# A change to a kernel

A Trainium2 kernel in raw Bass. Each change is traced through the code before it is run; then its result is given, and at the end why.

## The inputs

From the reference program:

~~~python
kernel_name = 'mk_macaron_d2_jaxref_r8_0b451f'
~~~

The reference program's inputs, by name, type and shape:

~~~text
L0_attn_x: float32 [4, 1024, 128]
L0_attn_w_qkv: float32 [384, 128]
L0_attn_b_qkv: float32 [384]
L0_attn_w_proj: float32 [128, 128]
L0_attn_b_proj: float32 [128]
L0_ffn_router_w: float32 [8, 128]
L0_ffn_w_gate: float32 [8, 256, 128]
L0_ffn_w_up: float32 [8, 256, 128]
L0_ffn_w_down: float32 [8, 128, 256]
L1_attn_Wq: float32 [16, 128, 8]
L1_attn_Wk: float32 [16, 128, 8]
L1_attn_Wv: float32 [16, 128, 8]
L1_attn_gn_weight: float32 [128]
L1_attn_gn_bias: float32 [128]
L1_attn_Wout: float32 [128, 128]
L1_ffn_w_gate: float32 [352, 128]
L1_ffn_w_up: float32 [352, 128]
L1_ffn_w_down: float32 [128, 352]
~~~

## The kernel

This version passes the check below. Parts that the changes do not touch are left out, as marked.

~~~python
import concourse.bass as bass
from concourse import mybir
from contextlib import ExitStack
F32 = mybir.dt.float32
F32R = mybir.dt.float32r
BF16 = mybir.dt.bfloat16
I32 = mybir.dt.int32
ALU = mybir.AluOpType
ACT = mybir.ActivationFunctionType
AX = mybir.AxisListType
P = 128
BATCH, SEQ, C = 4, 1024, 128
TOKENS = BATCH * SEQ
TILES = TOKENS // P
GT = 4
GROUPS = TILES // GT
GW = GT * P
BANK = 512
# ... lines 19 to 23 left out
HEADS, HD = 16, 8
BT = SEQ // P
ATT_SCALE = HD ** -0.5
PARTS = 3
JH = 4
HG = HEADS // JH
AG = BATCH * HG
SLOTS = 3
STRIP, STRIPS = 64, 2
TERMS = ((0, 3), (1, 2), (2, 1))
STRIP_ROWS = 6 * HD
INNER, FB = 352, 16
NB_C, NB_I = C // FB, INNER // FB
CHUNKS = [(lo, min(P, INNER - lo)) for lo in range(0, INNER, P)]
GU_TILES = -(-2 * INNER // P)
# ... lines 39 to 48 left out
        ins.then_inc(self.sem, 1)
def stage_sems(ctx, nc, name, sems):
    return {s: ctx.enter_context(nc.semaphore(f"{name}_{s}")) for s in sems.split()}
def macaron(nc, a, out):
    ctx = ExitStack()
    with ctx:
        def sb(name, shape, dt=F32):
            return ctx.enter_context(nc.sbuf_tensor(name, shape, dt))
        x = sb("x", [P, TILES, C])
        stats = sb("stats", [P, TILES, 6])
        mean = sb("mean", [P, TILES])
        rstd = sb("rstd", [P, TILES])
        ln_a, ln_b, ln_c = (sb(f"ln_{k}", [P, GT]) for k in "abc")
        ln_half, ln_minus, ln_perc, ln_eps = (sb(f"ln_{k}", [P, GT]) for k in ("half", "minus", "perc", "eps"))
        minus_half = sb("minus_half", [P, TILES])
        neg_magic = sb("neg_magic", [P, 1])
        ident = sb("ident", [P, P])
        xn = sb("xn", [P, 2, GW])
        PS = ctx.enter_context(nc.psum_tensor("PS", [P, 8 * BANK], F32))
        def bank(n, count=1):
            return PS[:, n * BANK:(n + count) * BANK]
        wg_hi = sb("wg_hi", [P, EXPERTS * FFN], F32R)
        wg_lo = sb("wg_lo", [P, EXPERTS * FFN], F32R)
        wu_hi = sb("wu_hi", [P, EXPERTS * FFN], F32R)
        wu_lo = sb("wu_lo", [P, EXPERTS * FFN], F32R)
        wd = sb("wd", [P, EXPERTS * FCH, C])
        wr = sb("wr", [P, EXPERTS])
        rank = sb("rank", [P, TILES, EXPERTS])
        xT_hi = sb("xT_hi", [P, 2 * GW], F32R)
        xT_lo = sb("xT_lo", [P, 2 * GW], F32R)
        plane = sb("plane", [P, TOKENS])
        xT, V = plane, plane[:, :].rearrange("p (t c) -> p t c", c=C)
        scores = sb("scores", [P, TILES, EXPERTS])
        gates = sb("gates", [P, TILES, EXPERTS])
        size, factor, below, first, second, masked = (
            sb(f"r_{k}", [P, TILES, EXPERTS]) for k in ("size", "factor", "below", "first", "second", "masked"))
        kept, shifted = (sb(f"r_{k}", [P, 2, TILES, EXPERTS]) for k in ("kept", "shifted"))
        top = sb("r_top", [P, TILES])
        largest, mult = (sb(f"r_{k}", [P, 2, TILES]) for k in ("largest", "mult"))
        shared = sb("shared", [P, 4096])
        sg = shared[:, 0:1024].rearrange("p (n w) -> p n w", n=2)
        h = shared[:, 1024:3072].rearrange("p (n w) -> p n w", n=4)
        xTf = shared[:, 3072:4096].rearrange("p (n w) -> p n w", n=2)
        parts = shared[:, 0:3072].bitcast(BF16).rearrange("p (u i k w) -> p u i k w", u=2, i=PARTS, k=2)
        OC = shared
        probs = sb("probs", [P, 2, JH, GW])
        wg_raw, wu_raw = (probs[:, k, :, :].rearrange("p j w -> p (j w)") for k in range(2))
        qkf = probs[:, 0, :, :].rearrange("p (u k) w -> p u k w", u=2)
        rest = probs[:, 1, :, :].rearrange("p (u k) w -> p u k w", u=2)
        wqkv = sb("wqkv", [P, 3 * C])
        wproj = sb("wproj", [P, C])
        b_qk = sb("b_qk", [P, 2])
        b_v = sb("b_v", [P, C])
        b_proj = sb("b_proj", [P, C])
        ident_b = sb("ident_b", [P, P], BF16)
        QS, ROOM = SLOTS * 2 * STRIPS * SEQ, 20480
        qk_all = sb("qk_all", [P, ROOM], BF16)
        qs = qk_all[:, 0:QS].rearrange("p (s k j w) -> p s k j w", s=SLOTS, k=2, j=STRIPS)
        Vg = sb("Vg", [P, 2, BT, JH, 32])
        SC = sb("SC", [P, 2, SEQ])
        compact_sums = sb("compact_sums", [P, HEADS * SEQ // P])
        OTs = sb("OTs", [P, SEQ])
        neg = sb("neg", [P, JH * BT])
        neg_half = [sb(f"neg_half{h}", [P, 2, STRIPS, STRIPS * BT]) for h in range(2)]
        neg_r = sb("neg_r", [P, 2, JH * BT])
        neg_p = sb("neg_p", [P, PARTS, JH * BT], BF16)
        negT = sb("negT", [PARTS * JH * BT, P], BF16)
        space = qk_all[:, :].bitcast(F32)
        taken = [0]
        def carve(n):
            taken[0] += n
            assert taken[0] <= ROOM // 2
            return space[:, taken[0] - n:taken[0]]
        wguT = sb("wguT", [P, 2 * INNER])
        wdT = sb("wdT", [P, len(CHUNKS), C])
        HW = GT * INNER
        fxn, xq, xqT, tcode, tstep = (carve(GW) for _ in range(5))
        hraw, ft1, ft2, hq = (carve(HW) for _ in range(4))
        hcode, hstep = ft1, ft2
        hqT = carve(len(CHUNKS) * GW).rearrange("p (c w) -> p c w", c=len(CHUNKS))
# ... lines 129 to 135 stand in the diff
        rxn, rxT, qd, kd = (carve(2 * P).rearrange("p (u w) -> p u w", u=2) for _ in range(4))
        pj = carve(8 * P).rearrange("p (u w) -> p u w", u=2)
        kT, vs = pj[:, :, P:2 * P], pj[:, :, 3 * P:4 * P]
        qm, vm = (carve(2 * JH * P).rearrange("p (u j w) -> p u j w", u=2, j=JH) for _ in range(2))
        rtmp, state = carve(P), carve(P)
        ro, cn = carve(2 * SEQ), carve(SEQ)
        rst = carve(12).rearrange("p (a k) -> p a k", k=3)
        moments, gm, gvar, grstd = carve(2), carve(4), carve(1), carve(1)
        pd = shared[:, 0:HG * JH * P].rearrange("p (g j l) -> p g j l", g=HG, j=JH)
        kconst = probs[:, :, :, :].rearrange("p a j w -> p (a j w)")
        at = [0]
        def const(n):
            at[0] += n
            return kconst[:, at[0] - n:at[0]]
        k_decay, k_row, k_col = const(HEADS * P), const(JH), const(JH * C).rearrange("p (j c) -> p j c", j=JH)
        k_qd, k_kd, k_blk, k_avg, k_g128 = const(P), const(C), const(C), const(C), const(1)
        wret = sb("wret", [P, 3 * C])
        wout = sb("wout", [P, C])
        gn = sb("gn", [P, 2])
        ld = stage_sems(ctx, nc, "ld", "fp4 ret wret x_first x_rest w wd small ident half att ones ident_b whi wlo stored")
        ln = stage_sems(ctx, nc, "ln", "stats link rstd")
        moe = {n: stage_sems(ctx, nc, f"moe{n}", "xn xT_ps xT hi lo logit_ps logits shifted exped gates gu silu0 silu h y x_acc")
               for n in (0, 2)}
        att = stage_sems(ctx, nc, "att", "xn xT_ps xTf qk_ps qkf_half qkv qkf rest1 part2 parts V to_dram0 to_dram1 strips filled read neg_step "
                    "neg_p neg_rows scoredT exped pad Vg pv evac moved sums inverse spread moved_last rec on proj biased added neg")
        fw = stage_sems(ctx, nc, "fw", "zero q t_ps t")
        ffn = stage_sems(ctx, nc, "ffn", "link centred xn t_exp t_step t_code xq xT_ps xT gu silu0 silu h "
                    "h_exp h_step h_code hq hT_ps hT y added")
        ret = stage_sems(ctx, nc, "ret", "step xn xT_ps xT proj pj masked vm scoreT decayed state o_ps o update moments "
                    "averaged gvar grstd cn y added")
        dve_step = ctx.enter_context(nc.semaphore("dve_step"))
        sums = nc.dram_tensor("sums", (BATCH, HEADS, SEQ), F32, kind="Internal").ap()
        inverse = nc.dram_tensor("inverse", (BATCH, HEADS, SEQ), F32, kind="Internal").ap()
        split = nc.dram_tensor("split", (2, PARTS, BATCH, C, SEQ), BF16, kind="Internal").ap()
        block = ctx.enter_context(nc.Block())
        E_LAST = GROUPS * EXPERTS
        def wait(eng, sem, value):
            if not isinstance(value, int) or value > 0:
                eng.wait_ge(sem, value)
        def more(g, ahead=1):
            return not isinstance(g, int) or g + ahead < GROUPS
        def later(g, first):
            return not isinstance(g, int) or g >= first
        def rolled(eng, turn):
            turn(0, 0)
            turn(1, 1)
            with eng.Fori(2, GROUPS - 3, 2) as g0:
                turn(g0, 0)
                turn(g0 + 1, 1)
            turn(GROUPS - 2, 0)
            turn(GROUPS - 1, 1)
        def ln_stats(dve, g):
            for j in range(GT):
                last = dve.bn_stats(stats[:, g * GT + j, :], x[:, g * GT + j, :])
            last.then_inc(ln["stats"], 1)
        LN_LINKS = 6
        def ln_finish(pool, n, g):
            link = Chain(pool, ln["link"])
            link.turn((n * GROUPS + g) * LN_LINKS)
            st = stats[:, bass.ds(g * GT, GT), :]
            tt = pool.tensor_tensor
            pool.wait_ge(ln["stats"], n * GROUPS + g + 1)
            tt(ln_a[:, :], st[:, :, 1], st[:, :, 4], ALU.add)
            tt(ln_b[:, :], st[:, :, 1], st[:, :, 4], ALU.subtract)
            link(tt(ln_c[:, :], st[:, :, 2], st[:, :, 5], ALU.add))
            tt(mean[:, bass.ds(g * GT, GT)], ln_a[:, :], (ln_minus if n in (3, 5) else ln_half)[:, :], ALU.mult)
            link(tt(ln_b[:, :], ln_b[:, :], ln_half[:, :], ALU.mult))
            link(tt(ln_c[:, :], ln_c[:, :], ln_perc[:, :], ALU.mult))
            link(tt(ln_b[:, :], ln_b[:, :], ln_b[:, :], ALU.mult))
            link(tt(ln_c[:, :], ln_c[:, :], ln_eps[:, :], ALU.add))
            link(tt(ln_c[:, :], ln_c[:, :], ln_b[:, :], ALU.add))
            last = tt(rstd[:, bass.ds(g * GT, GT)], ln_c[:, :], minus_half[:, 0:GT], ALU.pow)
            last.then_inc(ln["rstd"], 1)
            pool.wait_ge(ln["rstd"], n * GROUPS + g + 1)
        def normalise(dve, dst, n, g, done):
            t = g * GT
            dve.wait_ge(ln["rstd"], n * GROUPS + g + 1)
            for j in range(GT):
                last = dve.tensor_scalar(dst[:, j * P:(j + 1) * P], x[:, t + j, :], mean[:, bass.ds(t + j, 1)],
                                         rstd[:, bass.ds(t + j, 1)], ALU.subtract, ALU.mult)
# ... lines 216 to 224 left out
        def moe_transposes(pe, n, g, b):
            s = moe[n]
            pe.wait_ge(s["xn"], g + 1)
            wait(pe, s["xT"], g)
            for j in range(GT):
                last = pe.transpose(bank(b)[:, j * P:(j + 1) * P], xn[:, g % 2, j * P:(j + 1) * P], ident[:, :])
            last.then_inc(s["xT_ps"], 1)
        def moe_copy(act, n, g, b):
            act.wait_ge(moe[n]["xT_ps"], g + 1)
            act.activation(xT[:, g * GW:(g + 1) * GW], bank(b), ACT.Copy).then_inc(moe[n]["xT"], 1)
        def moe_logits(pe, n, g, b):
            s = moe[n]
            pe.wait_ge(s["xT"], g + 1)
            wait(pe, s["logits"], g)
            for j in range(GT):
                t = g * GT + j
                last = pe.matmul(bank(b)[:, j * EXPERTS:(j + 1) * EXPERTS], xT[:, t * P:(t + 1) * P], wr[:, :],
# ... lines 242 to 248 left out
        def moe_high(act, n, g):
            s = moe[n]
            act.wait_ge(s["xT"], g + 1)
            act.activation(xT_hi[:, bass.ds(g % 2 * GW, GW)], xT[:, bass.ds(g * GW, GW)], ACT.Copy).then_inc(s["hi"], 1)
        def moe_low(pool, n, g):
            s = moe[n]
            pool.wait_ge(s["hi"], g + 1)
            pool.tensor_tensor(xT_lo[:, bass.ds(g % 2 * GW, GW)], xT[:, bass.ds(g * GW, GW)],
# ... lines 257 to 261 left out
        def route(dve, chain, n, part, done):
# ... lines 263 to 267 left out
            S, G, A, F, D, O1, O2, M = (v[:, t, :] for v in (scores, gates, size, factor, below, first, second, masked))
# ... lines 269 to 274 left out
            yield
# ... lines 276 to 279 left out
            yield
# ... lines 281 to 283 left out
            yield
            chain(dve.tensor_tensor(O1, R, b(tops), ALU.is_equal))
            chain(dve.tensor_scalar(M, O1, -1.0, 1.0, ALU.mult, ALU.add))
            yield
            chain(dve.tensor_tensor(M, M, S, ALU.mult))
            chain(dve.scalar_tensor_tensor(M, O1, MASKED, M, ALU.mult, ALU.add))
            yield
            chain(dve.tensor_reduce(m[1], M, AX.X, ALU.max))
            dve.tensor_tensor(X[1], M, b(m[1]), ALU.subtract).then_inc(s["shifted"], 1)
            yield
# ... lines 294 to 296 left out
            yield
            chain.mark(dve.scalar_tensor_tensor(K[1], F, JITTER, D, ALU.mult, ALU.is_ge))
            chain(dve.tensor_tensor(O2, O2, R, ALU.mult))
            yield
            chain(dve.tensor_reduce(tops, O2, AX.X, ALU.max))
            chain(dve.tensor_tensor(O2, R, b(tops), ALU.is_equal))
            yield
# ... lines 304 to 307 left out
            yield
# ... lines 309 to 311 left out
            yield
# ... lines 313 to 315 left out
            yield
# ... lines 317 to 319 left out
            yield
        def moe_pe(pe, n):
            s = moe[n]
            def gate_up(g, e, ready):
                for f in range(FCH):
                    w = slice((e * FCH + f) * P, (e * FCH + f + 1) * P)
                    if ready is not None:
                        pe.wait_ge(s["h"], ready + f)
                    for lhs_hi, lhs_lo, b in ((wg_hi, wg_lo, f), (wu_hi, wu_lo, 2 + f)):
                        hi, lo = (t[:, bass.ds(g % 2 * GW, GW)] for t in (xT_hi, xT_lo))
                        pe.matmul(bank(b), lhs_hi[:, w], hi, start=True, stop=False)
                        pe.matmul(bank(b), lhs_hi[:, w], lo, start=False, stop=False)
                        last = pe.matmul(bank(b), lhs_lo[:, w], hi, start=False, stop=True)
                    last.then_inc(s["gu"], 1)
# ... lines 334 to 343 left out
            def first_group():
                left = None
                for e in range(EXPERTS):
                    if e + 1 < EXPERTS:
                        if n == 0 and (e + 1) % 2 == 0:
                            pe.wait_ge(ld["wlo"], e + 3)
                        gate_up(0, e + 1, FCH * e + 1)
                    else:
                        pe.wait_ge(s["lo"], 2)
                        gate_up(1, 0, FCH * e + 1)
# ... lines 354 to 371 left out
                    if n == 2 and e == 2:
                        pe.wait_ge(s["xT"], FRONTS[2][2][0] + 1)
                        att_project(pe, GROUPS - 1, 6)
            def group(g, last_group):
                for e in range(EXPERTS):
                    q = g * EXPERTS + e + 1
                    if e + 1 < EXPERTS:
                        gate_up(g, e + 1, FCH * (q - 1) + 1)
                    elif not last_group:
                        pe.wait_ge(s["lo"], g + 2)
                        gate_up(g + 1, 0, FCH * (q - 1) + 1)
# ... lines 383 to 392 left out
            gate_up(0, 0, None)
# ... lines 394 to 397 left out
        def moe_act(act, n):
            s = moe[n]
            def group(g, last_group):
                for e in range(EXPERTS):
                    q = g * EXPERTS + e
                    for f in range(FCH):
                        act.wait_ge(s["gu"], FCH * q + f + 1)
                        wait(act, s["h"], FCH * q)
                        act.activation(sg[:, f, :], bank(f), ACT.Silu).then_inc(s["silu"], 1)
# ... lines 407 to 423 left out
            act.activation(sg[:, 0, 0:1], ident[:, 0:1], ACT.Silu).then_inc(s["silu0"], 1)
            act.wait_ge(s["silu0"], 1)
# ... lines 426 to 456 left out
        def moe_dve(dve, chain, n, beside=iter(())):
            s = moe[n]
            def hidden(q, e):
                for f in range(FCH):
                    dve.wait_ge(s["silu"], FCH * q + f + 1)
# ... lines 462 to 556 left out
        def att_prep_pe(pe):
            s = att
            def transposes(g, u):
                pe.wait_ge(s["xn"], g + 1)
                wait(pe, s["xTf"], g - 1)
                for j in range(GT):
                    last = pe.transpose(bank(6 + u)[:, j * P:(j + 1) * P], xn[:, u, j * P:(j + 1) * P], ident[:, :])
# ... lines 564 to 648 left out
        def strip_load(sp, i):
            slot, b, hg = i % SLOTS, i // HG, i % HG
            for strip in range(STRIPS):
                group = bass.ds(hg * JH * HD + strip * STRIPS * HD, STRIPS * HD)
                first = strip * STRIP
                for q_part, k_parts in TERMS:
                    rows = slice(first, first + k_parts * HD)
                    first += k_parts * HD
# ... lines 657 to 729 left out
        def att_pe(pe):
# ... lines 731 to 733 left out
            def score(number, b, group, m):
                t, pair, half, slot = m // 4, m // 2 % 2, m % 2, group % SLOTS
                wait(pe, s["read"], number - 1)
                for strip in range(STRIPS):
                    at = slice(strip * STRIP, strip * STRIP + STRIP_ROWS)
                    last = pe.matmul(bank(b + strip), qs[at, slot, 0, pair, t * P:(t + 1) * P],
                                     qs[at, slot, 1, pair, half * GW:(half + 1) * GW], start=True, stop=True)
                last.then_inc(s["filled"], 1)
            def scoreT(r, n, pair):
                half, kt, slot = n // BT, n % BT, r % SLOTS
                for strip in range(STRIPS):
# ... lines 745 to 747 left out
                    pe.matmul(bank(RING_AT + use % RING), qs[rows, slot, 1, pair, kt * P:(kt + 1) * P],
                              qs[rows, slot, 0, pair, half * GW:(half + 1) * GW], start=True, stop=True).then_inc(s["scoredT"], 1)
            def values(r, n):
                half, kt = n // BT, n % BT
# ... lines 752 to 754 left out
                if kt == 0:
                    wait(pe, s["evac"], 2 * r + half)
# ... lines 757 to 760 left out
            def turn(i, first, second, third):
# ... lines 762 to 767 left out
                for n in range(STEPS):
# ... lines 769 to 773 left out
                    if first:
# ... lines 775 to 778 left out
                    if first and n == NEG_STEP:
# ... lines 780 to 788 left out
                    if not first:
# ... lines 790 to 808 left out
        def att_act(act):
# ... lines 810 to 818 left out
            def evacuate(r, half):
                act.wait_ge(s["pv"], STEPS * r + BT * (half + 1))
                wait(act, s["moved"], MOVED * r)
                act.activation(OTs[:, half * GW:(half + 1) * GW], bank(7), ACT.Copy).then_inc(s["evac"], 1)
# ... lines 823 to 897 left out
        def att_pool(pool):
# ... lines 899 to 905 left out
            def fill(r):
                wait(pool, s["pv"], STEPS * (r - 1))
                src = V[:, r // HG * BT:(r // HG + 1) * BT, r % HG * JH * HD:(r % HG + 1) * JH * HD]
                pool.tensor_copy(Vg[:, r % 2, :, :, 0:HD], src.rearrange("p t (j d) -> p t j d", d=HD)).then_inc(s["Vg"], 1)
# ... lines 910 to 951 left out
        def fp4(dve, chain, dst, src, amax, scale, t1, t2, nb, last_mul, prescale=1.0):
# ... lines 953 to 956 left out
            chain(dve.tensor_reduce(amax, blocks(src), AX.X, ALU.max, apply_absolute_value=True))
            yield
            chain(dve.tensor_scalar(scale, amax, 1.0 / 6.0, 1e-12, ALU.mult, ALU.max))
            yield
            chain(dve.reciprocal(amax, scale))
            yield
            chain(dve.tensor_scalar(amax, amax, DOWN, None, ALU.mult))
            yield
            if prescale != 1.0:
                chain(dve.tensor_scalar(scale, scale, prescale, None, ALU.mult))
                yield
            chain(dve.tensor_tensor(blocks(t1), blocks(src), wide(amax), ALU.mult))
            yield
            chain(dve.tensor_scalar(t2.bitcast(I32), t1.bitcast(I32), 0x7F800000, None, ALU.bitwise_and))
            yield
            chain(dve.tensor_scalar(t2, t2, 1.0, MAGIC, ALU.max, ALU.mult))
            yield
            chain(dve.tensor_tensor(t1, t1, t2, ALU.add))
            yield
            chain(dve.tensor_tensor(t1, t1, t2, ALU.subtract))
            yield
            last_mul(blocks(dst), blocks(t1), wide(scale))
        def fp4_weight_steps(dve, chain):
            dve.wait_ge(ld["fp4"], 48)
            for dst, src, nb, pre in ((wgu_q, wgu_raw, GU_TILES * NB_C, 1.0), (wdn_q, wdn_raw, NB_I, 0.5)):
                n = nb * FB
                yield from fp4(dve, chain, dst, src, amax[:, 0:nb], fscale[:, 0:nb], ft1[:, 0:n], ft2[:, 0:n], nb,
                               lambda o, i0, i1: dve.tensor_tensor(o, i0, i1, ALU.mult).then_inc(fw["q"], 1), pre)
                yield
        def fp4_weights_act(act):
            s = fw
            act.wait_ge(s["t_ps"], 1)
            for half in range(2):
                n = half * INNER, (half + 1) * INNER
                last = act.activation(wguT[:, n[0]:n[1]], PS[:, n[0]:n[1]], ACT.Copy)
# ... lines 992 to 995 left out
            last.then_inc(s["t"], 1)
        def fp4_weights_pe(pe):
            s = fw
            pe.wait_ge(s["q"], 1)
            for t in range(GU_TILES):
                n = min(P, 2 * INNER - t * P)
                last = pe.transpose(PS[:, t * P:t * P + n], wgu_q[0:n, t * P:(t + 1) * P], ident[0:n, 0:n])
            last.then_inc(s["t_ps"], 1)
            pe.wait_ge(s["q"], 2)
            for c, (lo, n) in enumerate(CHUNKS):
                last = pe.transpose(bank(3)[0:n, c * P:(c + 1) * P], wdn_q[:, lo:lo + n], ident[:, :])
            last.then_inc(s["t_ps"], 1)
        EXPONENT = 0x7F800000
        def q_blocks(v):
            return v.rearrange("p (n k) -> p n k", k=FB)
        def q_wide(v, nb):
            return v.unsqueeze(2).to_broadcast([P, nb, FB])
        def q_exponents(dve, link, src, code, step, amax, scale, nb, done):
            link(dve.tensor_reduce(amax, q_blocks(src), AX.X, ALU.max, apply_absolute_value=True))
            yield
            link(dve.tensor_scalar(scale, amax, 1.0 / 6.0, 1e-12, ALU.mult, ALU.max))
            link(dve.reciprocal(amax, scale))
            yield
            link(dve.tensor_scalar(amax, amax, DOWN, None, ALU.mult))
            link(dve.tensor_tensor(q_blocks(code), q_blocks(src), q_wide(amax, nb), ALU.mult))
            yield
            dve.tensor_scalar(step.bitcast(I32), code.bitcast(I32), EXPONENT, None, ALU.bitwise_and).then_inc(done, 1)
        def q_rounding_step(act, step):
            return act.activation(step, step, ACT.Relu, bias=neg_magic[:, 0:1], scale=MAGIC)
        def q_round(dve, link, code, step):
            link(dve.scalar_tensor_tensor(code, step, MAGIC, code, ALU.add, ALU.subtract))
            return dve.scalar_tensor_tensor(code, step, MAGIC, code, ALU.add, ALU.subtract)
        def done_groups(n):
            return 0 if n == 3 else GROUPS
        def ffn_tokens(dve, link, n, g):
            c = done_groups(n) + g
            dve.wait_ge(ffn["xn"], c + 1)
            wait(dve, ffn["xq"], c)
            yield from q_exponents(dve, link, fxn, tcode, tstep, tmax, tscale, GT * NB_C, ffn["t_exp"])
            yield
        def ffn_tokens_step(act, n, g):
            act.wait_ge(ffn["t_exp"], done_groups(n) + g + 1)
            q_rounding_step(act, tstep).then_inc(ffn["t_step"], 1)
        def ffn_tokens_round(dve, link, n, g):
            c = done_groups(n) + g
            dve.wait_ge(ffn["t_step"], c + 1)
            q_round(dve, link, tcode, tstep).then_inc(ffn["t_code"], 1)
            dve.wait_ge(ffn["t_code"], c + 1)
            wait(dve, ffn["xT_ps"], c)
            dve.tensor_tensor(q_blocks(xq), q_blocks(tcode), q_wide(tscale, GT * NB_C), ALU.mult).then_inc(ffn["xq"], 1)
        def ffn_hidden(dve, link, n, g):
            wait(dve, ffn["hq"], done_groups(n) + g)
            for _ in q_exponents(dve, link, hraw, hcode, hstep, amax, fscale, GT * NB_I, ffn["h_exp"]):
                pass
        def ffn_hidden_step(act, n, g):
            act.wait_ge(ffn["h_exp"], done_groups(n) + g + 1)
            q_rounding_step(act, hstep).then_inc(ffn["h_step"], 1)
        def ffn_hidden_round(dve, link, n, g):
            c = done_groups(n) + g
            dve.wait_ge(ffn["h_step"], c + 1)
            q_round(dve, link, hcode, hstep).then_inc(ffn["h_code"], 1)
        def ffn_normalise(act, n, g):
            c = done_groups(n) + g
            wait(act, ffn["t_exp"], c)
            act.wait_ge(ln["rstd"], n * GROUPS + g + 1)
            for j in range(GT):
                last = act.activation(fxn[:, j * P:(j + 1) * P], x[:, g * GT + j, :], ACT.Identity,
                                      bias=mean[:, g * GT + j:g * GT + j + 1])
            last.then_inc(ffn["centred"], 1)
            act.wait_ge(ffn["centred"], c - done_groups(n) // GROUPS)
            for j in range(GT):
                last = act.activation(fxn[:, j * P:(j + 1) * P], fxn[:, j * P:(j + 1) * P], ACT.Identity,
                                      scale=rstd[:, g * GT + j:g * GT + j + 1])
            last.then_inc(ffn["xn"], 1)
        def ffn_first(dve, n, link):
            wait(dve, ffn["t_exp"], done_groups(n))
            dve.wait_ge(ln["rstd"], n * GROUPS + 1)
            for j in range(GT):
                last = dve.tensor_scalar(fxn[:, j * P:(j + 1) * P], x[:, j, :], mean[:, j:j + 1], rstd[:, j:j + 1],
                                         ALU.add, ALU.mult)
# ... lines 1076 to 1092 stand in the diff
                dve.tensor_tensor(xs, bank(7), xs, ALU.add).then_inc(s["added"], 1)
            ffn_tokens_round(dve, link, n, 0)
            for _ in ffn_tokens(dve, link, n, 1):
                pass
            ffn_tokens_round(dve, link, n, 1)
            for g in range(GROUPS):
                products(g)
                dve.wait_ge(s["h"], (c0 + g + 1) * GT)
                if g + 2 < GROUPS:
                    for _ in ffn_tokens(dve, link, n, g + 2):
                        pass
                ffn_hidden(dve, link, n, g)
                if g + 2 < GROUPS:
                    ffn_tokens_round(dve, link, n, g + 2)
                ffn_hidden_round(dve, link, n, g)
                if g > 0:
                    add(g - 1)
                if n == 3 and g > 1:
                    dve.wait_ge(s["added"], c0 + g - 1)
                    ln_stats(dve, g - 2)
            if n == 3:
                dve.wait_ge(s["added"], c0 + GROUPS - 1)
                ln_stats(dve, GROUPS - 2)
            add(GROUPS - 1)
            dve.wait_ge(s["added"], c0 + GROUPS)
            if n == 3:
                ln_stats(dve, GROUPS - 1)
        def ffn_pool(pool, n):
            s = ffn
            for g in range(GROUPS):
                c = done_groups(n) + g
                if n == 3 and g > 2:
                    ln_finish(pool, 4, g - 3)
                pool.wait_ge(s["h_code"], c + 1)
                wait(pool, s["hT_ps"], 3 * c)
                pool.tensor_tensor(q_blocks(hq), q_blocks(hcode), q_wide(fscale, GT * NB_I), ALU.mult).then_inc(s["hq"], 1)
            if n == 3:
                for g in range(GROUPS - 3, GROUPS):
                    ln_finish(pool, 4, g)
        def ffn_act(act, n):
            s = ffn
            c0 = done_groups(n)
            def hiddenT(r, c):
                lo, w = CHUNKS[c]
                act.wait_ge(s["hT_ps"], 3 * (c0 + r) + c + 1)
                wait(act, s["y"], c0 + r)
                act.activation(hqT[0:w, c, :], bank(6 + c % 2)[0:w, :], ACT.Copy).then_inc(s["hT"], 1)
            def tokensT(g):
# ... lines 1141 to 1162 stand in the diff
                if g + 1 < GROUPS:
                    tokensT(g + 1)
                if g + 2 < GROUPS:
# ... lines 1166 to 1172 stand in the diff
                hiddenT(GROUPS - 1, c)
        def ffn_pe(pe, n):
            s = ffn
            c0 = done_groups(n)
            def tokens(g):
                pe.wait_ge(s["xq"], c0 + g + 1)
                wait(pe, s["hT"], 3 * (c0 + max(g - 1, 0)))
# ... lines 1180 to 1193 stand in the diff
                pe.wait_ge(s["hq"], c0 + r + 1)
                if c == 0:
                    pe.wait_ge(s["xT"], c0 + min(r + 2, GROUPS))
                    wait(pe, s["hT"], 3 * (c0 + r))
                elif c == 1:
                    wait(pe, s["added"], c0 + r)
                else:
                    pe.wait_ge(s["hT"], 3 * (c0 + r) + 1)
                for j in range(GT):
                    last = pe.transpose(bank(6 + c % 2)[0:w, j * P:(j + 1) * P],
                                        hq[:, j * INNER + lo:j * INNER + lo + w], ident[:, :])
                last.then_inc(s["hT_ps"], 1)
            def down(r):
                pe.wait_ge(s["hT"], 3 * (c0 + r + 1))
                for j in range(GT):
                    for c, (lo, w) in enumerate(CHUNKS):
                        last = pe.matmul(bank(7)[:, j * P:(j + 1) * P], hqT[0:w, c, j * P:(j + 1) * P], wdT[0:w, c, :],
# ... lines 1211 to 1219 stand in the diff
                if g + 1 < GROUPS:
                    tokens(g + 1)
# ... lines 1222 to 1228 stand in the diff
        Y_CHUNKS = range(3, 7)
        STATES = BT - 1
        NORM_LINKS, STATE_LINKS = 9, BT - 2
        RET_ADDED = (BATCH - 1) * len(Y_CHUNKS) + 2
        CHUNKS_ALL = BATCH * BT
        def batches(eng, batch):
            batch(0, False, False)
            with eng.Fori(1, BATCH - 1) as b:
                batch(b, True, False)
            batch(BATCH - 1, True, True)
        def outputs_of(b):
            return b % 2 * SEQ
        def ret_pe(pe):
            s = ret
            def transposeT(k, u):
                pe.wait_ge(s["xn"], k + 1)
                wait(pe, s["pj"], k - 1)
                pe.transpose(bank(4 + u)[:, 0:P], rxn[:, u, :], ident[:, :]).then_inc(s["xT_ps"], 1)
            def project(k, u):
                pe.wait_ge(s["xT"], k + 1)
                o = bank(4 + u)
                pe.matmul(o[:, 0:P], wret[:, 0:C], rxT[:, u, :], start=True, stop=True)
                pe.matmul(o[:, P:2 * P], wret[:, C:2 * C], rxT[:, u, :], start=True, stop=True)
                pe.matmul(o[:, 2 * P:4 * P], rxT[:, u, :], wret[:, C:3 * C], start=True, stop=True).then_inc(s["proj"], 1)
            def average(b):
                pe.wait_ge(s["moments"], b + 1)
                return pe.matmul(bank(7)[:, 3 * P:3 * P + 2], k_avg, moments[:, :], start=True, stop=True)
            def batch(b, beside, final):
                for c in range(BT):
                    k, u = b * BT + c, c % 2
                    more_chunks = not (final and c == BT - 1)
                    if more_chunks:
                        transposeT(k + 1, 1 - u)
                    pe.wait_ge(s["masked"], k + 1)
                    for g in range(HG):
                        wait(pe, s["decayed"], HG * k + g - 3)
                        pe.matmul(bank(g), kT[g * 32:(g + 1) * 32, u, :], qm[g * 32:(g + 1) * 32, u, :, :],
                                  start=True, stop=True).then_inc(s["scoreT"], 1)
                    if more_chunks:
                        project(k + 1, 1 - u)
                    wait(pe, s["o"], k)
                    if c > 0:
                        pe.wait_ge(s["state"], b * STATES + c)
                        pe.matmul(bank(6)[:, 0:P], state[:, :], qd[:, u, :], start=True, stop=False, skip_group_check=True)
                    pe.wait_ge(s["vm"], k + 1)
                    for j in range(JH):
                        for g in range(HG):
                            if j == 0:
                                pe.wait_ge(s["decayed"], HG * k + g + 1)
                            last = pe.matmul(bank(6)[g * 32:(g + 1) * 32, 0:P], vm[:, u, j, g * 32:(g + 1) * 32],
                                             pd[:, g, j, :], start=(c == 0 and j == 0), stop=(j == JH - 1), skip_group_check=True)
                    last.then_inc(s["o_ps"], 1)
                    if c == BT - 1:
                        break
                    if c == 0:
                        wait(pe, s["state"], b * STATES)
                    if beside and c == 1:
                        average(b - 1)
                    if beside and c in Y_CHUNKS:
                        pe.wait_ge(s["cn"], b)
                        for j in range(2):
                            t = 2 * (c - Y_CHUNKS[0]) + j
                            pe.matmul(bank(7)[:, (1 + j) * P:(2 + j) * P], cn[:, t * P:(t + 1) * P], wout[:, :], start=True, stop=True)
                    pe.matmul(bank(7)[:, 0:P], kd[:, u, :], vs[:, u, :], start=True, stop=True).then_inc(s["update"], 1)
            transposeT(0, 0)
            project(0, 0)
            batches(pe, batch)
            pe.wait_ge(s["state"], BATCH * STATES)
            average(BATCH - 1).then_inc(s["averaged"], 1)
            pe.wait_ge(s["cn"], BATCH)
            for half in range(2):
                for j in range(GT):
                    t = half * GT + j
                    last = pe.matmul(bank(2 * half)[:, j * P:(j + 1) * P], cn[:, t * P:(t + 1) * P], wout[:, :],
                                     start=True, stop=True)
                last.then_inc(s["y"], 1)
        def ret_act(act):
            s = ret
            def chunk_in(k, u):
                act.wait_ge(s["xT_ps"], k + 1)
                act.activation(rxT[:, u, :], bank(4 + u)[:, 0:P], ACT.Copy).then_inc(s["xT"], 1)
# ... lines 1310 to 1320 left out
        def ret_pool(pool):
# ... lines 1322 to 1338 left out
            for half in range(2):
                ln_finish(pool, 5, (BATCH - 1) * 2 + half)
        def ret_dve(dve, chain):
# ... lines 1342 to 1356 left out
            def group_moments(b):
                dve.wait_ge(s["o"], (b + 1) * BT)
                dve.wait_ge(s["o_ps"], (b + 1) * BT)
                for half in range(2):
                    last = dve.bn_stats(rst[:, 2 * half:2 * half + 2, :].rearrange("p a k -> p (a k)"),
                                        ro[:, bass.ds(outputs_of(b) + half * GW, GW)])
# ... lines 1363 to 1434 left out
            for half in range(2):
                dve.wait_ge(s["y"], half + 1)
                xs = x[:, bass.ds(b * BT + half * GT, GT), :].rearrange("p t c -> p (t c)")
                dve.tensor_tensor(xs, bank(2 * half), xs, ALU.add).then_inc(s["added"], 1)
            dve.wait_ge(s["added"], RET_ADDED)
            for half in range(2):
                ln_stats(dve, b * 2 + half)
        @block.sync
        def _(sp):
            head = HEAD[0] * GT
            sp.dma_start(x[:, 0:head, :], a["x"][0:head * P, :].rearrange("(t p) c -> p t c", p=P)).then_inc(ld["x_first"], 16)
            sp.dma_start(ident[:, :], a["ident"]).then_inc(ld["ident"], 16)
# ... lines 1447 to 1464 left out
            sp.dma_start(wgu_raw[0:2 * INNER - full, full:full + C], a["w_gu"][full:2 * INNER, :]).then_inc(ld["fp4"], 16)
# ... lines 1466 to 1471 left out
            for first, last in pieces:
                sp.wait_ge(ffn["added"], GROUPS + last)
                sp.dma_start(out[first * GW:last * GW, :].rearrange("(t p) c -> p t c", p=P),
                             x[:, first * GT:last * GT, :]).then_inc(ld["stored"], 16)
            sp.wait_ge(ld["stored"], 16 * len(pieces))
        @block.gpsimd
        def _(pool):
            pool.memset(minus_half[:, :], -0.5).then_inc(ld["half"], 1)
            pool.memset(neg_magic[:, :], -MAGIC).then_inc(ld["half"], 1)
            for tile, value in ((ln_half, 0.5), (ln_minus, -0.5), (ln_perc, 1.0 / C), (ln_eps, LN_EPS)):
                pool.memset(tile[:, :], value).then_inc(ld["half"], 1)
            pool.wait_ge(ld["half"], 6)
            moe_pool(pool, 0)
            pool.wait_ge(moe[0]["lo"], GROUPS)
            pool.wait_ge(ld["ident"], 16)
            pool.tensor_copy(ident_b[:, :], ident[:, :]).then_inc(ld["ident_b"], 1)
# ... lines 1488 to 1506 left out
        def _(dve):
# ... lines 1508 to 1515 left out
            def ahead():
                yield from fp4_weight_steps(dve, chain)
                yield from ffn_first(dve, 3, link)
# ... lines 1519 to 1528 left out
        def _(pe):
            pe.wait_ge(ld["ident"], 16)
# ... lines 1531 to 1544 left out
def kernel(**inputs):
# ... lines 1546 to 1554 left out
    arrays = {
# ... lines 1556 to 1560 left out
        "ident": np.eye(P, dtype=np.float32),
# ... lines 1562 to 1592 left out
~~~

## The check

Each version is built for the chip and then run in the instruction-level simulator with its race detector on. The run must end, and the outputs must be finite and agree with the reference within bounds. A version can fail by a data race, a semaphore race, a deadlock, NaN or inf, wrong values, a read of memory that it has not written, or a refusal by the build. The simulator fills memory that was never written with NaN and refuses most reads of bytes that still belong to an earlier tile. The race detector takes semaphore waits and drains, with what follows from them, as order. Queue order serves between TensorE's matmuls and transposes, except in the row-tile case below; on another engine it does not order a compute instruction's write after an earlier compute instruction's read, whatever the distance. It also counts as data races, when nothing orders them, two engines on one PSUM bank and 32-partition quadrant, reads included; two matmuls from different row tiles of one tiling mode into one bank and quadrant; and two Pool instructions in which different Q7 cores both read or both write the same 16 partitions, the cores being counted from each operand's start partition. A wait on an engine's compute instruction covers its earlier compute instructions. Most reads of SBUF or PSUM bytes last written under another tensor's name are refused, padding included.

## Change 1, to the kernel above

~~~diff
--- before.py
+++ after.py
@@ -129,7 +129,7 @@
         tmax, tscale = carve(GT * NB_C), carve(GT * NB_C)
         amax, fscale = carve(GT * NB_I), carve(GT * NB_I)
         assert GT * NB_I >= GU_TILES * NB_C
-        fsg = shared[:, 0:3 * INNER].rearrange("p (u w) -> p u w", u=3)
+        fsg = shared[:, 0:GT * INNER].rearrange("p (u w) -> p u w", u=GT)
         wgu_raw, wgu_q = hraw[:, 0:GU_TILES * P], hq[:, 0:GU_TILES * P]
         wdn_raw, wdn_q = hqT[:, 0, :][:, 0:INNER], hqT[:, 1, :][:, 0:INNER]
         taken[0] = 0
@@ -1076,17 +1076,21 @@
             last.then_inc(ffn["xn"], 1)
             yield
             yield from ffn_tokens(dve, link, n, 0)
-        def ffn_slot(n, g, j):
-            return (GT * (done_groups(n) + g) + j) % 3
+        SLOT, UP = 768, 384
+        PIECES = (((0, 0, INNER), (UP, INNER, BANK - UP), (BANK, INNER + BANK - UP, UP + INNER - BANK)),
+                  ((0, 0, BANK // 2), (BANK // 2, BANK // 2, INNER - BANK // 2), (UP, INNER, INNER)))
+        def ffn_gate(j):
+            return PS[:, j * SLOT:j * SLOT + INNER]
+        def ffn_up(j):
+            return PS[:, j * SLOT + UP:j * SLOT + UP + INNER]
         def ffn_dve(dve, link, n):
             s = ffn
             c0 = done_groups(n)
             def products(g):
                 for j in range(GT):
-                    u = ffn_slot(n, g, j)
                     dve.wait_ge(s["silu"], (c0 + g) * GT + j + 1)
-                    dve.tensor_tensor(hraw[:, j * INNER:(j + 1) * INNER], fsg[:, u, :],
-                                      bank(2 * u + 1)[:, 0:INNER], ALU.mult).then_inc(s["h"], 1)
+                    dve.tensor_tensor(hraw[:, j * INNER:(j + 1) * INNER], fsg[:, j, :], ffn_up(j),
+                                      ALU.mult).then_inc(s["h"], 1)
             def add(g):
                 dve.wait_ge(s["y"], c0 + g + 1)
                 xs = x[:, g * GT:(g + 1) * GT, :].rearrange("p t c -> p (t c)")
@@ -1141,22 +1145,20 @@
                 act.wait_ge(s["xT_ps"], c0 + g + 1)
                 wait(act, s["gu"], (c0 + g) * GT)
                 act.activation(xqT, bank(6), ACT.Copy).then_inc(s["xT"], 1)
-            def silu(g, js):
-                for j in js:
-                    u = ffn_slot(n, g, j)
+            def silu(g):
+                for j in range(GT):
                     act.wait_ge(s["gu"], (c0 + g) * GT + j + 1)
-                    wait(act, s["h"], (c0 + g) * GT + j - 2)
-                    act.activation(fsg[:, u, :], bank(2 * u)[:, 0:INNER], ACT.Silu).then_inc(s["silu"], 1)
+                    wait(act, s["h"], (c0 + g - 1) * GT + j + 1)
+                    act.activation(fsg[:, j, :], ffn_gate(j), ACT.Silu).then_inc(s["silu"], 1)
             ffn_tokens_step(act, n, 0)
             ffn_normalise(act, n, 1)
             ffn_tokens_step(act, n, 1)
             tokensT(0)
-            act.activation(fsg[:, ffn_slot(n, 0, 0), 0:1], ident[:, 0:1], ACT.Silu).then_inc(s["silu0"], 1)
+            act.activation(fsg[:, 0, 0:1], ident[:, 0:1], ACT.Silu).then_inc(s["silu0"], 1)
             act.wait_ge(s["silu0"], c0 // GROUPS + 1)
-            silu(0, (0, 1, 2))
+            silu(0)
             ffn_normalise(act, n, 2)
             for g in range(GROUPS):
-                silu(g, (3,))
                 if g > 0:
                     for c in range(len(CHUNKS)):
                         hiddenT(g - 1, c)
@@ -1166,7 +1168,7 @@
                     ffn_tokens_step(act, n, g + 2)
                 ffn_hidden_step(act, n, g)
                 if g + 1 < GROUPS:
-                    silu(g + 1, (0, 1, 2))
+                    silu(g + 1)
                 if g + 3 < GROUPS:
                     ffn_normalise(act, n, g + 3)
             for c in range(len(CHUNKS)):
@@ -1180,14 +1182,13 @@
                 for j in range(GT):
                     last = pe.transpose(bank(6)[:, j * P:(j + 1) * P], xq[:, j * P:(j + 1) * P], ident[:, :])
                 last.then_inc(s["xT_ps"], 1)
-            def gate_up(g, js):
-                for j in js:
-                    u = ffn_slot(n, g, j)
-                    pe.wait_ge(s["xT"], c0 + g + 1)
-                    wait(pe, s["h"], (c0 + g) * GT + j - 2)
-                    for half in range(2):
-                        last = pe.matmul(bank(2 * u + half)[:, 0:INNER], xqT[:, j * P:(j + 1) * P],
-                                         wguT[:, half * INNER:(half + 1) * INNER], start=True, stop=True)
+            def gate_up(g):
+                pe.wait_ge(s["xT"], c0 + g + 1)
+                for j in range(GT):
+                    wait(pe, s["h"], (c0 + g - 1) * GT + j + 1)
+                    for to, first, w in PIECES[j % 2]:
+                        last = pe.matmul(PS[:, j * SLOT + to:j * SLOT + to + w], xqT[:, j * P:(j + 1) * P],
+                                         wguT[:, first:first + w], start=True, stop=True)
                     last.then_inc(s["gu"], 1)
             def hiddenT(r, c):
                 lo, w = CHUNKS[c]
@@ -1211,9 +1212,8 @@
                                          start=(c == 0), stop=(c == len(CHUNKS) - 1))
                 last.then_inc(s["y"], 1)
             tokens(0)
-            gate_up(0, (0, 1, 2))
+            gate_up(0)
             for g in range(GROUPS):
-                gate_up(g, (3,))
                 if g > 0:
                     for c in range(len(CHUNKS)):
                         hiddenT(g - 1, c)
@@ -1222,7 +1222,7 @@
                 if g > 0:
                     down(g - 1)
                 if g + 1 < GROUPS:
-                    gate_up(g + 1, (0, 1, 2))
+                    gate_up(g + 1)
             for c in range(len(CHUNKS)):
                 hiddenT(GROUPS - 1, c)
             down(GROUPS - 1)
~~~

### Trace

1. Hunks in order.
- `fsg` grows from `shared[:, 0:1056]` (3 slots) to `shared[:, 0:1408]` (4 slots).
- `ffn_slot` goes. `SLOT=768`, `UP=384`, `PIECES`, `ffn_gate(j)` and `ffn_up(j)` arrive, placing four slots in PS columns 0 to 3040. `products` reads `fsg[:, j, :]` and `ffn_up(j)` and increments `h`.
- ACT `silu(g)` runs j = 0..3, waits on `h` at `(c0+g-1)*GT+j+1`, and reads `ffn_gate(j)`. The warm-up writes `fsg[:, 0, 0:1]`, and the separate `silu(g, (3,))` calls go.
- PE `gate_up(g)` writes three pieces per j, waits once on `xT`, waits on `h` per j, and increments `gu` once per j. The calls with `(3,)` go.

2. Geometry by hand, with banks of 512 columns.
- j=0: gate 0..352 (bank 0), up 384..736 (banks 0 and 1).
- j=1: base 768, gate 768..1120 (banks 1 and 2), up 1152..1504 (bank 2).
- j=2: base 1536, gate 1536..1888 (bank 3), up 1920..2272 (banks 3 and 4).
- j=3: base 2304, gate 2304..2656 (banks 4 and 5), up 2688..3040 (bank 5).
Banks 6 and 7 are untouched, so the transposes and `down` keep theirs. Bank 1 is now shared by slots 0 and 1, and bank 4 by slots 2 and 3.

3. Does each matmul piece stay in one bank and cover the right weights? Even j: (0, 0, 352); (384, 352, 128) ends at 512; (512, 480, 224) ends at 736. The weight columns are 0..352, 352..480 and 480..704. Odd j: (0, 0, 256) covers 768..1024; (256, 256, 96) covers 1024..1120; (384, 352, 352) covers 1152..1504. The weights are again 0..704 with no gap. All pieces are within a bank and the values are right.

4. Could `start=True` of one piece spoil another in the same bank? The Trainium skill (PSUM) says the flag clears has_written bits, not data. Every piece is a complete single-matmul group with `start=True, stop=True`, so nothing later accumulates onto a cleared neighbour. Data survives.

5. Are the engine reads legal? `ffn_up(0)` spans banks 0 and 1 in one VectorE operand, and `ffn_gate(1)` spans banks 1 and 2 for ScalarE. The skill's advanced details allow one instruction to read several PSUM banks. The product has one PSUM input and one SBUF input, with SBUF output. Legal.

6. Counts. `gu` still rises 4 per group, as do `silu` and `h`. For c0=0, g=0 the `h` waits have values 0-4+j+1 = -3..0, skipped by `wait`. For g=1 they are 1..4. For g=7 they are 25..28. With c0=8, g=0 they are 29..32, which the previous FFN's products supply. Each j therefore waits for the previous group's product of the same j.

7. Is there a cycle? At the end of PE trip g, `gate_up(g+1)` waits on `h` up to 4(c0+g)+4. That needs `products(g)`, which needs `silu(g)`, issued at the end of ACT trip g-1 (or in the prologue for g=0) and fed by the earlier `gate_up(g)`. `tokensT(g+1)` waits on `gu` at (c0+g+1)*4, all given by `gate_up(g)`. DVE reaches `products(g)` after `add(g-2)`, whose `y` comes from `down(g-2)`, earlier on PE than `gate_up(g)`. No cycle shows in the printed waits.

8. Now the shared banks within one group, g=0, c0=0. The PE issues j=0 and signals `gu`=1. It goes straight to j=1, whose `wait(pe, s["h"], ...)` has value -2 and is skipped, and whose first piece writes 768..1024 in bank 1. Meanwhile ACT runs silu 0 after `gu`≥1, and DVE runs product 0 after `silu`≥1, reading 384..736 in banks 0 and 1. Does anything order the DVE read in bank 1 against the PE write in bank 1? Product 0 waits for `silu`≥1, which implies only `gu`≥1, that is j=0's matmuls. The j=1 matmul waits for no product of this group. Neither direction has an edge.

9. The same for reads. ACT's silu 1 reads `ffn_gate(1)`, with 768..1024 in bank 1, after `gu`≥2 and with its `h` wait skipped. DVE product 0 reads bank 1 after `silu`≥1. Silu 1 comes after silu 0 on ACT, but does not wait for `h`≥1; product 0 does not wait for `silu`≥2. Two engines read bank 1, all four quadrants, with no order. The skill states that the hardware raises a collision for ScalarE and VectorE reads of one bank and quadrant, disjoint columns included.

10. Do later groups close it? At g=3, c0=0, j=1, both PE and ACT wait for `h`≥10, which is group 2's product 1. Group 3's product 0 is `h`=13. Still open. At j=3 the wait is 12, while product 2 of group 3, reading `ffn_up(2)` up to column 2272 in bank 4, is 15; silu 3 reads from 2304 in bank 4. Open as well. At g=7 the numbers become 30 against 29 only for product 1 and product 0 of that same group; the wait value for j=1 is 26, so the gap remains.

11. Within a slot, bank 0 holds gate 0 and up 0. Product 0 follows silu 0 by `silu`, so that pair is ordered. In the next group PE j=0 writes bank 1's lower part after `h` ≥ 4(g-1)+1, but silu 1 and product 1 of the previous group are not tied by that value: product 0 done says nothing of silu 1, a reader of bank 1. PE's `xT` wait covers `tokensT` of that group. In the loop `tokensT(g+1)` is issued after `silu(g)`, so its increment covers the earlier ACT reads. That one is closed.

12. `fsg` columns 1056..1408 newly overlap moe `h` and `pd`. Silu 3's write follows `gu`, hence PE's earlier work including its reads of those buffers. The remaining ordering towards `pd` and the DVE writers rests partly on omitted lines. It is not needed for the finding.

13. Weighing: geometry, weights, counts and progress hold, and values would be right on an orderly schedule. The certain fault is unordered access to bank 1 (and 4): PE's j=1 write and ACT's silu 1 read against DVE's product 0, already in the first FFN group. The forecast is a data race through a PSUM bank conflict.

Verdict before the run: it fails with a data race (chance of passing: 4 in 100).

### Result

The version failed with a data race.

~~~text
PsumBankConflict: PSUM bank conflict (core 0): DVE READ(PS) and the earlier PE WRITE(PS) both use PSUM bank 1, partitions 0-31, and nothing orders them: the earlier instruction is PE instruction #5905 and engine DVE is only synchronized with PE instructions through #5904.
Prior Instruction I-17538 :  PE Matmult out=[dt.float32@PS_set+768:[[4096, 128], [1, 256]]] in=[dt.float32@wguT_set:[[704, 128], [1, 256]], dt.float32@qk_all_set+1152:[[10240, 128], [1, 128]]] start_tensor_calc=True stop_tensor_calc=True tile_size=(128, 128) tile_position=(0, 0) 
Current Instruction I-9026 : DVE TensorTensor wait:S[ffn_silu]>=1 out=[dt.float32@qk_all_set+2560:[[10240, 128], [1, 352]]] in=[dt.float32@shared_set:[[4096, 128], [1, 352]], dt.float32@PS_set+384:[[4096, 128], [1, 352]]] op=AluOpType.mult  update:S[ffn_h]++1
~~~

## Trying a fix

Steps 8 and 9 already found this. `PS_set+768` is the first piece of j=1, PE #5905; `PS_set+384` is product 0's `ffn_up(0)`, whose `silu`>=1 covers PE only through #5904. Making each product wait for its pair's second silu cures bank 4 too.

~~~diff
--- before.py
+++ after.py
@@ -1089,5 +1089,5 @@
             def products(g):
                 for j in range(GT):
-                    dve.wait_ge(s["silu"], (c0 + g) * GT + j + 1)
+                    dve.wait_ge(s["silu"], (c0 + g) * GT + j // 2 * 2 + 2)
                     dve.tensor_tensor(hraw[:, j * INNER:(j + 1) * INNER], fsg[:, j, :], ffn_up(j),
                                       ALU.mult).then_inc(s["h"], 1)
~~~

Products now wait for silu counts 2, 2, 4, 4 within a group. Silu 1 or 3 implies the PE pieces of its pair, so both PE and ACT have left bank 1 or 4 before DVE reads it. The next group's `h` waits then carry that order back to PE. No silu needs a product of its own group, so no cycle appears. Left-out users of `shared` and PSUM at the phase borders remain the main risk. Chance of passing: 88 in 100.

The patched version passed the check.

The pass confirms that one changed wait clears the reported conflict and that no second fault shows in the simulator; the patched version was not run on a chip. It cures the fault for banks 1 and 4 and keeps the four slots. Product 0 gives up its overlap with slot 1's matmuls and silu, and product 2 gives up the same with slot 3's. The two pairs were not tested apart.

## Why change 1 failed

The deciding rule is that two engines on one PSUM bank and 32-partition quadrant need an order, disjoint columns included; it stands in the check and on the skill's PSUM page. Before the change, `bank(2 * u + half)` gave each slot two banks of its own, so per-slot semaphores were enough.

A chip would be exposed too: the skill reports PSUM_COLLISION and wrong read data when such accesses overlap. How often they would overlap here is not known.

The trace in hindsight. Step 8 decided it, with the wait at -2 skipped. The slot ranges, the `h` waits 1 to 4, 25 to 28 and 29 to 32, and step 10's 10 against 13, 12 against 15 and 26 against 29 hold on recount. Step 9's second pair, silu 1 against product 0 in bank 1, is real by the printed waits, but the run stopped at the first; the patched version's wait orders both. Step 12 rested partly on left-out lines for `pd` and the MoE buffers. The patched version keeps the same `fsg` width and passed, which supports those orders in the simulator only.

To carry over. When PSUM slots are packed closer than whole banks, list the banks of each slot and check that every pair of engines on a shared bank and 32-partition quadrant is ordered, neighbouring slots of the same group included. Per-slot semaphores do not order slot j's reader against slot j+1's writer or reader.
